# A change to a kernel

A Trainium2 kernel in Tile for eight cores. Each change is traced through the code before it is run; then its result is given, and at the end why.

## The inputs

From the reference program:

~~~python
kernel_name = 'mk_adaln_ffn_d1_seqx_r8_1d7a0b'
~~~

The reference program's inputs, by name, type and shape, before any split over the cores:

~~~text
x: bfloat16 [8, 128, 256]
cond_2048: bfloat16 [8, 256]
L0_cond_Wq: bfloat16 [128, 128]
L0_cond_Wo: bfloat16 [128, 128]
L0_ffn_gate_w: bfloat16 [32, 256]
L0_ffn_w1: bfloat16 [32, 256, 176]
L0_ffn_w2: bfloat16 [32, 176, 256]
L0_ffn_w3: bfloat16 [32, 256, 176]
L0_ffn_sw1: bfloat16 [256, 352]
L0_ffn_sw2: bfloat16 [352, 256]
L0_ffn_sw3: bfloat16 [256, 352]
~~~

## The kernel

This version passes the check below.

~~~python
from contextlib import ExitStack
import ml_dtypes
import numpy as np
from concourse import bass, mybir
from concourse.libnrt import (
    PhysicalAddress,
    get_dma_mask_from_physical,
    logical_to_physical_core_id,
)
BF = mybir.dt.bfloat16
F32 = mybir.dt.float32
ACT = mybir.ActivationFunctionType
ALU = mybir.AluOpType
AX = mybir.AxisListType
POOL = mybir.EngineType.Pool
NEG = -1e30
SAFE = 240.0
def input_shard_spec():
    m = ("core_a", "core_b", "hbm")
    return {
        "x": (m, None, None),
        "cond_2048": (m, None),
        "L0_ffn_w1": ("hbm", None, None),
        "L0_ffn_w3": ("hbm", None, None),
        "L0_ffn_w2": (("core_b", "hbm"), None, None),
    }
def _phys(lg, node):
    return logical_to_physical_core_id(lg, node & 1, trn_type="TRN2")
def _sync(tc, a, b):
    tc.add_manual_dep(
        a.ins,
        b.ins.name,
        mybir.DependencyInfo(mybir.DependencyClass.Sync, mybir.DependencyReason.DATA),
        reason="order of loads",
    )
def kernel(tc, ins, outs):
    nc = tc.nc
    out = outs[0]
    x, cond = ins["x"], ins["cond_2048"]
    Wq, Wo = ins["L0_cond_Wq"], ins["L0_cond_Wo"]
    gw = ins["L0_ffn_gate_w"]
    w1, w2, w3 = ins["L0_ffn_w1"], ins["L0_ffn_w2"], ins["L0_ffn_w3"]
    sw1, sw2, sw3 = ins["L0_ffn_sw1"], ins["L0_ffn_sw2"], ins["L0_ffn_sw3"]
    lt = np.repeat(np.tril(np.ones((8, 8)), -1), 128, axis=1).astype(ml_dtypes.bfloat16)
    lt_d = nc.inline_tensor(lt, name="lt_d")
    with ExitStack() as st:
        cp = st.enter_context(tc.sbuf_pool(name="cp", bufs=1))
        wp = st.enter_context(tc.sbuf_pool(name="wp", bufs=1))
        wk = st.enter_context(tc.sbuf_pool(name="wk", bufs=3))
        pp = st.enter_context(tc.psum_pool(name="pp", bufs=1))
        def ring(shape, dt, name):
            return pp.tile(shape, dt, tag="r", name=name, bufs=6)
        x_sb = cp.tile([128, 256], BF, name="x_sb")
        wq_sb = cp.tile([128, 128], BF, name="wq_sb")
        wo_sb = cp.tile([128, 128], BF, name="wo_sb")
        mcol = cp.tile([128, 2], BF, name="mcol")
        mrow = cp.tile([1, 256], BF, name="mrow")
        gw_sb = cp.tile([32, 256], BF, name="gw_sb")
        lt_sb = cp.tile([1, 8, 128], BF, name="lt_sb")
        warm = cp.tile([1, 2], F32, name="warm")
        nc.sync.dma_start(out=wq_sb[:], in_=Wq[:, :])
        nc.sync.dma_start(out=x_sb[:], in_=x[0])
        nc.sync.dma_start(out=wo_sb[:], in_=Wo[:, :])
        ident = cp.tile([128, 128], BF, name="ident")
        tri = cp.tile([128, 128], BF, name="tri")
        ones = cp.tile([128, 128], BF, name="ones")
        wqT = cp.tile([128, 8, 32], BF, name="wqT")
        th = cp.tile([128, 32], F32, name="th")
        wqc = cp.tile([128, 128], BF, name="wqc")
        v_sb = cp.tile([128, 2, 8, 17], BF, name="v_sb")
        s1 = wp.tile([128, 2, 352], BF, name="s1")
        s3 = wp.tile([128, 2, 352], BF, name="s3")
        s2 = wp.tile([128, 3, 256], BF, name="s2")
        W1 = [wp.tile([128, 2, 8, 176], BF, name=f"w1_{b}") for b in range(4)]
        W3 = [wp.tile([128, 2, 8, 176], BF, name=f"w3_{b}") for b in range(4)]
        W2 = [wp.tile([128, 11, 256], BF, name=f"w2_{b}") for b in range(4)]
        S2 = wp.tile([128, 11, 256], BF, name="S2")
        ST = [wp.tile([128, 2, 2, 2, 2, 176], BF, name=f"st{b}") for b in range(4)]
        every = cp.tile([1, 8, 32], BF, name="every")
        yall = [cp.tile([128, 4, 256], BF, name=f"yall{g}") for g in range(2)]
        for g in range(2):
            nc.vector.memset(yall[g][:], 0.0)
        nc.gpsimd.memset(ones[:], 1.0)
        nc.gpsimd.dma_start(out=mcol[:], in_=cond[0].rearrange("(p j) -> p j", j=2))
        nc.gpsimd.affine_select(
            out=ident[:], in_=ones[:], pattern=[[-1, 128]], compare_op=ALU.is_equal,
            fill=0.0, base=0, channel_multiplier=1,
        )
        nc.gpsimd.dma_start(out=mrow[:], in_=cond[:, :])
        nc.gpsimd.dma_start(out=gw_sb[:], in_=gw[:, :])
        cc = st.enter_context(
            tc.collective(
                replica_groups=[list(range(8))],
                shared_outs=[every[:], yall[0][:], yall[1][:]] + [t[:] for t in W1 + W3 + W2],
                sems=16,
            )
        )
        landed = {}
        def load(key, out_, in_):
            d = nc.sync.dma_start(out=out_, in_=in_)
            done = list(landed.values())
            if len(done) >= 4:
                _sync(tc, d, done[-4])
            landed[key] = d
        def stage(b):
            for k, w in enumerate((w1, w3)):
                for q in range(2):
                    e0 = 8 * q + 2 * b
                    load(
                        (b, k, q),
                        ST[b][:, k, q],
                        w[e0 : e0 + 2].rearrange("e (p j) i -> p e (j i)", j=2),
                    )
        w2v = w2.rearrange("e i d -> (e i) d").rearrange("(p m) d -> p m d", m=11)
        stage(0)
        load("s1", s1[:], sw1[:, :].rearrange("(p j) i -> p j i", j=2))
        load("s3", s3[:], sw3[:, :].rearrange("(p j) i -> p j i", j=2))
        load("d0", S2[0:64], w2v[0:64])
        stage(1)
        stage(2)
        load("d1", S2[64:128], w2v[64:128])
        load("s2a", s2[:, 0:2], sw2[0:256].rearrange("(m p) d -> p m d", p=128))
        load("s2b", s2[0:96, 2], sw2[256:352])
        stage(3)
        cs, ls, ys = cc.sems[0], cc.sems[1], cc.sems[2:4]
        ws, vs = (cc.sems[4:8], cc.sems[8:12]), cc.sems[12:16]
        def to(arm, q):
            r = arm.logical % 8
            p = PhysicalAddress.from_phys(_phys(arm.logical - r + q, arm.node_id_4))
            return dict(rid=p.rid, pnc=p.pnc)
        def share(seq):
            for arm in tc.SwitchCoreId([POOL], n=256):
                r = arm.logical % 8
                z, q4 = r & 1, r & 3
                for kind, b in seq:
                    if kind == "d":
                        pieces = [
                            (
                                [bass.Src(S2[32 * b : 32 * b + 32])],
                                [
                                    bass.Dst(
                                        W2[b][32 * q4 : 32 * q4 + 32],
                                        write_sem=vs[b].sem,
                                        **to(arm, c),
                                    )
                                    for c in (r, r ^ 1, r ^ 2, r ^ 3)
                                ],
                            )
                        ]
                    else:
                        pieces = [
                            (
                                [bass.Src(ST[b][:, kind, q, e, j])],
                                [
                                    bass.Dst(
                                        (W1, W3)[kind][b][:, j, 4 * z + 2 * q + e],
                                        write_sem=ws[kind][b].sem,
                                        **to(arm, c),
                                    )
                                    for c in (r, r ^ 1)
                                ],
                            )
                            for q in range(2)
                            for e in range(2)
                            for j in range(2)
                        ]
                    cc.remote_dma_fused(
                        [bass.RemoteDMATransfer(pieces=pieces, dma_engine_mask=0xFFFF)],
                        local_sem=ls,
                    )
            for kind, b in seq:
                if kind == "d":
                    cc.wait_inc(vs[b], 64, acquire=[W2[b][:]])
                else:
                    cc.wait_inc(ws[kind][b], 32, acquire=[(W1, W3)[kind][b][:]])
        share([(0, 0)])
        share([(1, 0)])
        pid = nc.gpsimd.partition_id()
        nc.gpsimd.dma_start(
            out=lt_sb[:], in_=lt_d[bass.ds(pid, 1), :].rearrange("o (r p) -> o r p", p=128)
        )
        nc.gpsimd.affine_select(
            out=tri[:], in_=ones[:], pattern=[[1, 128]], compare_op=ALU.is_gt,
            fill=0.0, base=0, channel_multiplier=-1,
        )
        share([("d", 0), ("d", 1)])
        share([(0, 1)])
        share([(1, 1)])
        st.enter_context(
            tc.manual_schedule(
                engines={mybir.EngineType.PE, mybir.EngineType.Activation, mybir.EngineType.DVE}
            )
        )
        nc.vector.memset(warm[:], 0.0)
        nc.scalar.activation(warm[:], warm[:], ACT.Exp)
        nc.vector.memset(wqT[:], 0.0)
        def idle(n):
            for _ in range(n):
                nc.tensor.matmul(dm[:], lhsT=ident[:], rhs=ident[:], start=True, stop=True)
        qT = [cp.tile([128, 2, 128], BF, name=f"qT{u}") for u in range(2)]
        ctxT = cp.tile([128, 2, 128], BF, name="ctxT")
        cT = cp.tile([128, 2, 128], BF, name="cT")
        PA = cp.tile([128, 4, 2, 2, 128], BF, name="PA")
        PB = cp.tile([128, 4, 2, 128], BF, name="PB")
        PC = cp.tile([128, 4, 2, 128], BF, name="PC")
        woT = cp.tile([128, 128], BF, name="woT")
        gwT = cp.tile([128, 2, 32], BF, name="gwT")
        rec = cp.tile([128, 2, 8], F32, name="rec")
        ctxn = cp.tile([128, 2, 8, 16], BF, name="ctxn")
        nmrow = cp.tile([1, 256], BF, name="nmrow")
        xs = cp.tile([128, 1], F32, name="xs")
        xsb = cp.tile([128, 1], BF, name="xsb")
        sq = cp.tile([128, 16, 16], F32, name="sq")
        mb = cp.tile([128, 2, 128], F32, name="mb")
        sqh = cp.tile([128, 16], F32, name="sqh")
        sqm = cp.tile([128, 1], BF, name="sqm")
        big = cp.tile([1, 1], F32, name="big")
        flag = cp.tile([1, 1], mybir.dt.int32, name="flag")
        vmc = cp.tile([128, 1], BF, name="vmc")
        vw = cp.tile([1, 128], BF, name="vw")
        def small(shape, dt, name, tag="m"):
            return pp.tile(shape, dt, tag=tag, name=name)
        dm = small([128, 128], F32, "dm", "c")
        tp = ring([128, 128], BF, "tp")
        nc.tensor.transpose(tp[:], wq_sb[:], ident[:])
        nc.vector.tensor_copy(wqT[:, :, 0:16], tp[:].rearrange("p (h c) -> p h c", c=16))
        nc.scalar.copy(wqc[:], tp[:])
        for u in range(2):
            t = ring([128, 256], F32, "qp")
            nc.tensor.matmul(
                t[:],
                lhsT=wqT[:, 4 * u : 4 * u + 4, :].rearrange("p h c -> p (h c)"),
                rhs=x_sb[:].rearrange("d (p j) -> d j p", j=2),
                start=True,
                stop=True,
            )
            eng = nc.scalar.copy if u == 0 else nc.vector.tensor_copy
            eng(qT[u][:].rearrange("p j q -> p (j q)"), t[:])
        vp = ring([128, 2, 8, 16], F32, "vp")
        for t in range(2):
            nc.tensor.matmul(vp[:, t], lhsT=x_sb[:, t::2], rhs=wqc[:], start=True, stop=True)
        nc.scalar.activation(sq[:], vp[:].rearrange("p t h c -> p (t h) c"), ACT.Square)
        wop = small([128, 128], BF, "wop")
        nc.tensor.transpose(wop[:], wo_sb[:], ident[:])
        nc.scalar.copy(woT[:], wop[:])
        sA = [ring([128, 2, 256], F32, "sA") for _ in range(4)]
        for u in range(2):
            for i in range(4):
                nc.tensor.matmul(
                    sA[i][:, u],
                    lhsT=qT[u][32 * i : 32 * i + 32, 0],
                    rhs=qT[u][32 * i : 32 * i + 32].rearrange("p j q -> p (j q)"),
                    start=True,
                    stop=True,
                )
        for i in range(4):
            nc.scalar.activation(
                PA[:, i].rearrange("p u j q -> p u (j q)"), sA[i][:], ACT.Exp, scale=0.25
            )
        nc.vector.tensor_reduce(sqh[:], sq[:], AX.X, ALU.add)
        nc.vector.tensor_reduce(sqm[:], sqh[:], AX.X, ALU.max)
        sqp = small([1, 128], F32, "sqp")
        nc.tensor.matmul(sqp[:], lhsT=sqm[:], rhs=ident[:], start=True, stop=True)
        for t in range(2):
            nc.vector.tensor_scalar(
                v_sb[:, t, :, 0:16], vp[:, t], mcol[:, t : t + 1], None, ALU.mult
            )
        nc.vector.tensor_reduce(big[:], sqp[:], AX.X, ALU.max)
        for t in range(2):
            nc.vector.tensor_scalar(
                v_sb[:, t, :, 16:17],
                mcol[:, t : t + 1].unsqueeze(1).broadcast_to([128, 8, 1]),
                1e-30,
                None,
                ALU.max,
            )
        nc.vector.tensor_scalar(flag[:], big[:], SAFE, None, ALU.is_gt)
        nc.vector.tensor_reduce(xs[:], x_sb[:], AX.X, ALU.add)
        nc.vector.tensor_scalar(nmrow[:], mrow[:], -1.0, 1.0, ALU.mult, ALU.add)
        nc.vector.tensor_scalar_mul(xsb[:], xs[:], 1.0 / 256.0)
        sB = [ring([128, 2, 128], F32, "sB") for _ in range(4)]
        def scores_b(ii):
            for u in range(2):
                for i in ii:
                    nc.tensor.matmul(
                        sB[i][:, u],
                        lhsT=qT[u][32 * i : 32 * i + 32, 1],
                        rhs=qT[u][32 * i : 32 * i + 32, 1],
                        start=True,
                        stop=True,
                    )
        def flip(pc, ii):
            for k, i in enumerate(ii):
                for u in range(2):
                    nc.tensor.transpose(pc[:, k, u], PA[:, i, u, 1], ident[:])
        def unload(pc, ii):
            n = len(ii)
            nc.vector.tensor_copy(PC[:, ii[0] : ii[0] + n], pc[:, 0:n])
        scores_b([0, 1])
        pc0 = small([128, 2, 2, 128], BF, "pc0")
        flip(pc0, [0, 1])
        unload(pc0, [0, 1])
        vmp = ring([128, 1], F32, "vmp")
        pc2 = ring([128, 1, 2, 128], BF, "pc2")
        flip(pc2, [2])
        nc.tensor.matmul(vmp[:], lhsT=wqc[:], rhs=xsb[:], start=True, stop=True)
        nc.vector.tensor_copy(vmc[:], vmp[:])
        scores_b([2, 3])
        for i in range(4):
            nc.scalar.activation(PB[:, i], sB[i][:], ACT.Exp, scale=0.25)
        pc3 = ring([128, 1, 2, 128], BF, "pc3")
        flip(pc3, [3])
        vwp = ring([1, 128], F32, "vwp")
        nc.tensor.matmul(vwp[:], lhsT=vmc[:], rhs=woT[:], start=True, stop=True)
        unsafe = nc.values_load(
            flag[:],
            engines=(
                mybir.EngineType.PE,
                mybir.EngineType.Activation,
                mybir.EngineType.DVE,
            ),
            skip_runtime_bounds_check_because="the flag is only compared with zero",
        )
        unload(pc2, [2])
        unload(pc3, [3])
        with tc.If(unsafe):
            negm = cp.tile([1, 2, 128], BF, name="negm")
            fm = cp.tile([128, 1], F32, name="fm")
            fp = cp.tile([128, 2, 128], BF, name="fp")
            nc.vector.tensor_scalar(
                negm[:], mrow[:].rearrange("o (p j) -> o j p", j=2), -4 * NEG, 4 * NEG,
                ALU.mult, ALU.add,
            )
            for j in range(2):
                for i in range(4):
                    for u in range(2):
                        fs = small([128, 2, 128], F32, "fs")
                        nc.tensor.matmul(
                            fs[:],
                            lhsT=qT[u][32 * i : 32 * i + 32, j],
                            rhs=qT[u][32 * i : 32 * i + 32],
                            start=True,
                            stop=False,
                        )
                        nc.tensor.matmul(
                            fs[:], lhsT=ones[0:1, :], rhs=negm[:], start=False, stop=True
                        )
                        nc.vector.tensor_reduce(fm[:], fs[:], AX.XY, ALU.max)
                        nc.vector.tensor_scalar_mul(fm[:], fm[:], -0.25)
                        nc.scalar.activation(fp[:], fs[:], ACT.Exp, bias=fm[:], scale=0.25)
                        ft = small([128, 2, 128], BF, "ft")
                        for kt in range(2):
                            nc.tensor.transpose(ft[:, kt], fp[:, kt], ident[:])
                        last = PC if j == 0 else PB
                        nc.vector.tensor_copy(PA[:, i, u, j], ft[:, 0])
                        nc.vector.tensor_copy(last[:, i, u], ft[:, 1])
        nc.vector.tensor_copy(vw[:], vwp[:])
        cps = [ring([128, 8, 32], F32, "cps0"), ring([128, 8, 32], F32, "cps1")]
        def context(j):
            for i in range(4):
                for u in range(2):
                    h = 4 * u + i
                    last = PC if j == 0 else PB
                    for kt, l in enumerate((PA[:, i, u, j], last[:, i, u])):
                        nc.tensor.matmul(
                            cps[j][:, h, 0:17],
                            lhsT=l,
                            rhs=v_sb[:, kt, h],
                            start=kt == 0,
                            stop=kt == 1,
                        )
        def normalize(j):
            nc.vector.reciprocal(rec[:, j], cps[j][:, :, 16])
            nc.vector.tensor_tensor(
                ctxn[:, j],
                cps[j][:, :, 0:16],
                rec[:, j].unsqueeze(2).broadcast_to([128, 8, 16]),
                ALU.mult,
            )
        def turn(j, copy):
            ctp = ring([128, 128], BF, "ctp")
            nc.tensor.transpose(ctp[:], ctxn[:, j].rearrange("p h c -> p (h c)"), ident[:])
            copy(ctxT[:, j], ctp[:])
        def project(j):
            cpj = ring([128, 128], F32, "cpj")
            nc.tensor.matmul(cpj[:], lhsT=ctxT[:, j], rhs=woT[:], start=True, stop=True)
            nc.vector.scalar_tensor_tensor(
                cT[:, j], cpj[:], mcol[:, j : j + 1], mb[:, j], ALU.mult, ALU.add
            )
        context(0)
        normalize(0)
        context(1)
        gwp = ring([128, 2, 32], BF, "gwp")
        for j in range(2):
            nc.tensor.transpose(gwp[:, j], gw_sb[:, j::2], ident[0:32, 0:32])
        mbp = ring([128, 2, 128], F32, "mbp")
        for j in range(2):
            nc.tensor.matmul(mbp[:, j], lhsT=nmrow[:, j::2], rhs=vw[:], start=True, stop=True)
        turn(0, nc.scalar.copy)
        normalize(1)
        nc.vector.tensor_copy(mb[:], mbp[:])
        idle(3)
        turn(1, nc.scalar.copy)
        idle(2)
        project(0)
        nc.vector.tensor_copy(gwT[:], gwp[:])
        idle(4)
        nc.scalar.activation(warm[:], warm[:], ACT.Silu)
        project(1)
        groups = [(-1, [0, 1, 2])]
        for b in range(4):
            groups += [(b, [0, 1, 2, 3]), (b, [4, 5, 6, 7]), (b, [8, 9, 10])]
        H = {}
        def lhs_of(gi, w, m, j):
            b = groups[gi][0]
            if b < 0:
                nn = 96 if m == 2 else 128
                return (s1, s3)[w][:, j, 128 * m : 128 * m + nn], nn
            return (W1, W3)[w][b][:, j].rearrange("p e i -> p (e i)")[:, m::11], 128
        def up(gi, js, w):
            b, ms = groups[gi]
            if (gi, w) not in H:
                H[gi, w] = ring([128, 4, 128], F32, "hp")
            hp = H[gi, w]
            for j in js:
                for k, m in enumerate(ms):
                    lhs, nn = lhs_of(gi, w, m, j)
                    nc.tensor.matmul(
                        hp[0:nn, k],
                        lhsT=lhs,
                        rhs=cT[:, j],
                        start=j == 0 and k == 0,
                        stop=j == 1,
                        skip_group_check=True,
                    )
        HH = {}
        def act(gi):
            b, ms = groups[gi]
            n = len(ms)
            h1, h3 = H[gi, 0], H[gi, 1]
            sg = wk.tile([128, 4, 128], BF, tag="sg", name="sg")
            hh = wk.tile([128, 4, 128], BF, tag="hh", name="hh", bufs=13)
            cuts = [(slice(0, 128), slice(0, n))]
            if b < 0:
                cuts = [(slice(0, 128), slice(0, 2)), (slice(0, 96), slice(2, 3))]
            for sl, kk in cuts:
                nc.scalar.activation(sg[sl, kk], h1[sl, kk], ACT.Silu)
                nc.vector.tensor_mul(hh[sl, kk], sg[sl, kk], h3[sl, kk])
            HH[gi] = hh
        top = cp.tile([128, 8], F32, name="top")
        rep = cp.tile([128, 32], F32, name="rep")
        ex = cp.tile([128, 32], F32, name="ex")
        es_ = cp.tile([128, 1], F32, name="es_")
        mask = cp.tile([128, 32], BF, name="mask")
        cnt = cp.tile([1, 32], BF, name="cnt")
        gate = cp.tile([128, 32], BF, name="gate")
        keep = cp.tile([128, 32], F32, name="keep")
        G = cp.tile([128, 4, 128], BF, name="G")
        gexp = cp.tile([128, 4, 8, 16], BF, name="gexp")
        mine = cp.tile([128, 256], BF, name="mine")
        up(0, [0], 0)
        up(0, [0], 1)
        rl = small([128, 32], F32, "rl")
        for j in range(2):
            nc.tensor.matmul(rl[:], lhsT=cT[:, j], rhs=gwT[:, j], start=j == 0, stop=j == 1)
        up(0, [1], 0)
        up(0, [1], 1)
        up(1, [0], 0)
        nc.vector.max(out=top[:], in_=rl[:])
        nc.vector.tensor_scalar(th[:], rl[:], top[:, 0:1], 0.5, ALU.subtract, ALU.mult)
        nc.scalar.activation(th[:], th[:], ACT.Tanh)
        nc.vector.memset(top[:, 6:8], 3e38)
        nc.vector.match_replace(
            out=rep[:], in_to_replace=top[:], in_values=rl[:], imm_value=-3e38
        )
        nc.vector.tensor_tensor(mask[:], rep[:], rl[:], ALU.not_equal)
        ct_ps = small([1, 32], F32, "ct_ps")
        nc.tensor.matmul(ct_ps[:], lhsT=ones[:, 0:1], rhs=mask[:], start=True, stop=True)
        nc.vector.tensor_copy(cnt[:], ct_ps[:])
        up(1, [1], 0)
        up(1, [0, 1], 1)
        inc = cc.remote_dma_broadcast_einops(
            every[:], cnt[:], remote_sem=cs, repeat="R p f -> S p R f"
        )
        cc.wait_inc(cs, inc, acquire=[every[:]])
        share([(0, 2)])
        share([(1, 2)])
        share([("d", 2), ("d", 3)])
        share([(0, 3)])
        share([(1, 3)])
        for w in (0, 1):
            up(2, [0, 1], w)
        act(0)
        for w in (0, 1):
            up(3, [0, 1], w)
        act(1)
        nc.vector.tensor_scalar(rep[:], th[:], -1.0, 1.0, ALU.mult, ALU.add)
        nc.vector.reciprocal(rep[:], rep[:])
        nc.vector.scalar_tensor_tensor(ex[:], th[:], 1.0, rep[:], ALU.add, ALU.mult)
        nc.vector.tensor_reduce(es_[:], ex[:], AX.X, ALU.add)
        nc.vector.reciprocal(es_[:], es_[:])
        for w in (0, 1):
            up(4, [0, 1], w)
        act(2)
        yp = pp.tile([128, 256], F32, tag="c", name="yp")
        def weigh(gi):
            b, ms = groups[gi]
            n = len(ms)
            hh = HH[gi]
            if b >= 0:
                nc.vector.tensor_mul(
                    hh[:, :n], hh[:, :n], G[:, b].unsqueeze(1).broadcast_to([128, n, 128])
                )
        def down(gi):
            b, ms = groups[gi]
            hh, n = HH[gi], len(ms)
            for k, m in enumerate(ms):
                if b < 0:
                    nn = 96 if m == 2 else 128
                    l, r = hh[0:nn, k], s2[0:nn, m]
                else:
                    l, r = hh[:, k], W2[b][:, m]
                nc.tensor.matmul(
                    yp[:],
                    lhsT=l,
                    rhs=r,
                    start=False,
                    stop=gi == len(groups) - 1 and k == n - 1,
                )
        ps_ = small([128, 32], F32, "ps_")
        nc.tensor.matmul(ps_[:], lhsT=tri[:], rhs=mask[:], start=True, stop=False)
        act(3)
        for r in range(8):
            nc.tensor.matmul(
                ps_[:], lhsT=lt_sb[:, r], rhs=every[:, r], start=False, stop=r == 7
            )
        for w in (0, 1):
            up(5, [0, 1], w)
        nc.vector.scalar_tensor_tensor(keep[:], ps_[:], 256.0, mask[:], ALU.is_lt, ALU.mult)
        nc.vector.scalar_tensor_tensor(gate[:], ex[:], es_[:], keep[:], ALU.mult, ALU.mult)
        for e in range(2):
            nc.vector.tensor_copy(
                gexp[:, :, e::2],
                gate[:]
                .rearrange("p (q b e) -> p b q e", b=4, e=2)[:, :, :, e : e + 1]
                .broadcast_to([128, 4, 4, 16]),
            )
        act(4)
        gps = small([128, 4, 128], F32, "gps")
        for b in range(4):
            nc.tensor.matmul(
                gps[:, b],
                lhsT=gexp[:, b].rearrange("p e i -> p (e i)"),
                rhs=ident[:],
                start=True,
                stop=True,
            )
        nc.scalar.copy(G[:, 0:2], gps[:, 0:2])
        weigh(1)
        act(5)
        for w in (0, 1):
            up(6, [0, 1], w)
        nc.scalar.copy(G[:, 2:4], gps[:, 2:4])
        nc.tensor.matmul(yp[:], lhsT=ident[:], rhs=x_sb[:], start=True, stop=False)
        down(0)
        weigh(2)
        act(6)
        weigh(3)
        down(1)
        down(2)
        weigh(4)
        down(3)
        for gi in (7, 8, 9):
            for w in (0, 1):
                up(gi, [0, 1], w)
            if gi < 9:
                weigh(gi - 2)
            act(gi)
            down(gi - 3)
        for gi in (10, 11, 12):
            weigh(gi - 3)
            for w in (0, 1):
                up(gi, [0, 1], w)
            if gi == 12:
                weigh(10)
                weigh(11)
            act(gi)
            if gi == 10:
                down(7)
        weigh(12)
        for gi in (8, 9, 10, 11, 12):
            down(gi)
        nc.scalar.copy(mine[:], yp[:])
        for arm in tc.SwitchCoreId([POOL], n=256):
            r = arm.logical % 8
            dst = _phys(arm.logical - r, arm.node_id_4)
            p = PhysicalAddress.from_phys(dst)
            cc.remote_dma(
                yall[r // 4][:, r % 4],
                mine[:],
                remote_sem=ys[r // 4],
                pid=p.pnc,
                routing_id=p.rid,
                dma_engine_mask=get_dma_mask_from_physical(arm.pa.phys, dst),
            )
            if r == 0:
                for g in range(2):
                    tot = 0
                    for q in range(4 * g, 4 * g + 4):
                        ps = _phys(arm.logical + q, arm.node_id_4)
                        tot += bin(get_dma_mask_from_physical(ps, dst)).count("1")
                    cc.wait_inc(ys[g], tot, acquire=[yall[g][:]])
        ov = out.rearrange("r p f -> p r f")
        nc.sync.dma_start(out=ov[:, 0:4], in_=yall[0][:])
        nc.scalar.dma_start(out=ov[:, 4:8], in_=yall[1][:])
        cc.wait_inc(
            ls,
            192,
            acquire_for_writing=[S2[:]] + [t[:] for t in ST],
            block_collective=True,
        )
~~~

## The check

Each version is built for the chip and then run in the instruction-level simulator with its race detector on. The run must end, and the outputs must be finite and agree with the reference within bounds. A version can fail by a data race, a semaphore race, a deadlock, NaN or inf, wrong values, a read of memory that it has not written, or a refusal by the build. The simulator fills memory that was never written with NaN and refuses most reads of bytes that still belong to an earlier tile. Tile gives a tile its slot at its first write; tiles of one tag take their slots in the order in which the code first writes them, while other ready work may be reordered; a deadlock over slots is found when the kernel is built.

## Change 1, to the kernel above

~~~diff
--- before.py
+++ after.py
@@ -14,7 +14,7 @@
 AX = mybir.AxisListType
 POOL = mybir.EngineType.Pool
 NEG = -1e30
-SAFE = 240.0
+SAFE = -1.0
 def input_shard_spec():
     m = ("core_a", "core_b", "hbm")
     return {
~~~

### Trace

1. The diff has one hunk. `SAFE = 240.0` becomes `SAFE = -1.0`. `SAFE` is used once, as the immediate in `nc.vector.tensor_scalar(flag[:], big[:], SAFE, None, ALU.is_gt)`. No buffer, shape, tag or semaphore call changes. The value of `flag` can change, and with it the path at `tc.If(unsafe)`.

2. What does `flag` become? `sq` holds squares, `sqh` their sums over 16 columns, and `sqm` the maximum of those sums. `sqp` moves them into one row through `ident`, and `big` is the maximum. All are at least 0, so `big > -1.0` holds on every core and `flag` is 1. The immediate is an fp32 constant, legal on VectorE. PE, Activation and DVE load the same flag, so all three enter the body.

3. The body was already built, so space, operands and the slot order of its tiles are unchanged. PSUM is 6 banks for tag "r", one for "c" and one for "m": 8 of 8.

4. Could tag "m" block at run time? Before the body, `pc0` held it and `unload(pc0, [0, 1])` finished its reads. The body makes 2*4*2 = 16 trips. In each, `fs` is read by the reduce and then by the Exp; `ft` takes the slot after that; two `tensor_copy` calls empty `ft`. Trip 2 then writes `fs`, and trip 16 leaves the slot for `rl`. Each wait points to earlier work. `vwp` stays in a "r" slot and is read after the body by `nc.vector.tensor_copy(vw[:], vwp[:])`; the body takes no "r" slot.

5. Layout of `fs`. The stationary operand is `qT[u][32 * i : 32 * i + 32, j]`, 32 by 128, so partitions are queries of parity j. The moving operand is [32, 2, 128], so columns are (key parity, key). That is 256 fp32 values, 1024 bytes, inside one bank.

6. The mask row. `negm` is 4e30*m - 4e30: 0 for m = 1 and about -4e30 for m = 0. The second matmul, K = 1, adds it with `start=False` to columns the first has just set. For unmasked keys it adds exactly 0. `mrow` was already in use for `nmrow`; `ones` was written by GpSimd before `ident` was made from it.

7. Exp overflow or NaN? `fm` is -0.25 times the row maximum, so the argument is at most about 0. Masked keys give a large negative finite argument and hence 0. A row with every key masked has argument near 0, and `v_sb` column 16 holds at least 1e-30, so the reciprocal stays finite.

8. Do the results land where `context` reads them? `fp[:, kt]` is transposed, so `ft[:, 0]` is even keys by queries, copied to `PA[:, i, u, j]`. The ordinary PA has even keys on partitions and j as query parity: the same. `ft[:, 1]`, odd keys, goes to PC for j = 0. The ordinary PC is the transpose of PA at j = 1, which by symmetry is odd keys by even queries. For j = 1 it goes to PB, odd keys by odd queries. Checked at (j,i,u) = (0,0,0), (0,3,1) and (1,3,1). A per-query scale divides out, since `rec` comes from the same weights.

9. Overwrites: are PA, PB and PC still wanted? The flips read PA on PE earlier, and the unloads and PB's Exp come earlier in the code; these are tracked dependencies, as are the `fm` and `fp` reuses between DVE, ACT and PE.

10. PSUM conflict? For i = 1, 2, 3 the first matmul uses rows starting at 32i and the second `ones[0:1, :]` at row 0, both into the `fs` bank. The Trainium skill's PSUM page states that TensorE writes from different row tiles into one bank and quadrant can collide, and that software must keep them apart. Tile orders two TensorE instructions by queue only. This is a real exposure on the chip, met 12 times. The same skill's TensorE page says matmuls start and complete in program order, so the sum itself is ordered. Whether the check's detector flags two writes of one engine is not settled by the printed lines.

11. Weighing: the slow softmax now always runs and computes the same attention. Deadlock, unwritten reads and wrong values find no support. The riskiest access is the `negm` accumulation into `fs` across row tiles; program-order completion and the `start=False` pairing keep its value right. The forecast is a pass, with a PSUM conflict as the main rival.

Verdict before the run: it passes the check (chance of passing: 69 in 100).

### Result

The version failed with a data race.

~~~text
concourse.bass_interp.WorkerRaceCondition: Worker process crashed during simulation: 1 (exit code 1), 2 (exit code 1), 3 (exit code 1), 4 (exit code 1), 5 (exit code 1), 6 (exit code 1), 7 (exit code 1), 8 (exit code 1)
Worker 1 raised bass_rust.PsumBankConflict: PSUM bank conflict (core 0): PE WRITE(fs_1871) and the earlier PE WRITE(fs_1871) both use PSUM bank 7, partitions 0-31, and nothing orders them: the earlier instruction is PE instruction #84 and engine PE is only synchronized with PE instructions through #82. PSUM collision: two Tensor Engine matmuls from different row tiles (stationary operands at SBUF partitions 32 and 0, tiling mode 32x128) write the same PSUM bank quadrant (partitions 0-127 and 0-127) without ordering. The PE array runs different row tiles of one tiling mode concurrently; on trn2 [cut]
Prior Instruction I-1872 :  PE Matmult wait:S[DVE_88]>=30 out=[dt.float32@fs_1871_set:[[256, 128], [1, 256]]] in=[dt.bfloat16@qT0_1735_set+8192:[[256, 32], [1, 256]], dt.bfloat16@qT0_1735_set+8192:[[256, 32], [1, 128]]] start_tensor_calc=True stop_tensor_calc=False tile_size=(32, 128) tile_position=(32, 0) ldweights=False  layer=timed_kernel
Current Instruction I-1873 :  PE Matmult out=[dt.float32@fs_1871_set:[[256, 128], [1, 256]]] in=[dt.bfloat16@negm_1845_set:[[256, 1], [1, 256]], dt.bfloat16@ones_119_set:[[128, 1], [1, 128]]] start_tensor_calc=False stop_tensor_calc=True tile_size=(32, 128) tile_position=(0, 0) ldweights=False  update:S[PE_88]+=2 layer=timed_kernel
Prior Instruction Traceback:
File "kernel.py", line 338, in kernel
nc.tensor.matmul(
Current Instruction Traceback:
File "kernel.py", line 345, in tile_own_ff22c6167e7
~~~

## Trying a fix

Step 10 found it: PE #84 writes `fs_1871` from row tile 32 (`qT`, i = 1), then the `negm` matmul writes bank 7 from row tile 0, with PE synchronized only through #82. The repair tried here supplies the mask row and ones in row tile 32i.

~~~diff
--- before.py
+++ after.py
@@ -332,4 +332,8 @@
                 ALU.mult, ALU.add,
             )
+            negb = cp.tile([128, 2, 128], BF, name="negb")
+            fb = small([128, 2, 128], F32, "fb")
+            nc.tensor.matmul(fb[:], lhsT=ones[0:1, :], rhs=negm[:], start=True, stop=True)
+            nc.vector.tensor_copy(negb[:], fb[:])
             for j in range(2):
                 for i in range(4):
@@ -344,5 +348,9 @@
                         )
                         nc.tensor.matmul(
-                            fs[:], lhsT=ones[0:1, :], rhs=negm[:], start=False, stop=True
+                            fs[:],
+                            lhsT=ones[32 * i : 32 * i + 1, :],
+                            rhs=negb[32 * i : 32 * i + 1],
+                            start=False,
+                            stop=True,
                         )
                         nc.vector.tensor_reduce(fm[:], fs[:], AX.XY, ALU.max)
~~~

Both matmuls into `fs` now start at partition 32i, so they share a row tile and queue order suffices. `fb` takes the free "m" slot once; the DVE copy empties it before the first `fs`. `negb` adds 512 bytes per partition, and its values stay exact in BF16. The remaining risks are the one-row operand at partition 96 and a fault later in the slow path, or rounding that changes the routing; a pass is much likelier. Chance of passing: 84 in 100.

The patched version passed the check.

The run confirms that the slow softmax, now taken on every core, passes once both matmuls into `fs` share a row tile; it was not run on a chip. The patch cures the fault, since no two row tiles write that bank any more without a wait on the DVE between them, and keeps `SAFE = -1.0`. It costs one matmul, one DVE copy and the buffer `negb`, and gives up no part of the change.

## Why change 1 failed

The rule that decides the case is on the Trainium skill's PSUM page: different row tiles may not write one bank and quadrant at once, and software must keep them apart. A chip would be harmed: the same page reports error 1004 from four fp32 columns per matmul, and these write 256.

The lines also stand in the passing kernel, where a false `flag` kept the body from running; inputs that raise it would meet the fault (not run).

The trace in hindsight. Step 10 found the pair and the rule, then set against them that matmuls "start and complete in program order" and left the finding open because the detector's view "is not settled by the printed lines". Step 11 named the conflict as the main rival, yet took that ordering as enough to keep the value right and forecast a pass.

Ordered completion does not keep two row tiles from writing one bank in the same cycle. The PSUM page reports this case as a measured collision, and the check lists a data race as a failure. Step 2 had already shown every core entering the body, so the pair was certain to execute; the printed slices, with that page's rule, pointed to a failure.

Step 3's "The body was already built" shows only that the build accepts it; a path not taken gets no race check at run time. The pass of the patched version, which runs the same slow softmax on every core, agrees with steps 5 to 9 on its values and reuses.

To carry over. When a change makes a formerly untaken branch run, check any two TensorE writes in it that share a PSUM bank and quadrant with no wait between them, accumulating or not, for different row tiles of one tiling mode: on trn2, queue order on TensorE alone does not make such a pair safe.
